# Four-layer hybrid transformer with causal, biased and gated token-selection attention

A Trainium2 kernel in raw Bass, and a series of changes to it. Each change is traced through the code, then its result is given.

The kernel loops over eight batch items with `nc.Fori(0, B)`; in each trip every engine but the sync engine runs its own instruction queue through the four entries of `LAYERS`. The tensor engine writes products and transposes into two rings of four PSUM banks, `ps_s` and `ps_t`. Most `ps_s` banks are emptied by the vector engine and most `ps_t` banks by the scalar engine, and the counters `s_full`, `s_used`, `t_full` and `t_used` order filling and emptying by slot number. GpSimd masks queries, splits keys into two parts, scales probabilities and computes inverse deviations, each step with its own semaphore. The first layer's input for the next batch item is prepared during the current trip, and a barrier clears the counters between trips.

## The inputs

The reference program's inputs, by name, type and shape:

~~~text
L0_attn_a_x: float32 [8, 512, 256]
L0_attn_a_Wq: float32 [256, 256]
L0_attn_a_Wk: float32 [256, 256]
L0_attn_a_Wv: float32 [256, 256]
L0_attn_a_Wo: float32 [256, 256]
L0_attn_b_w_qkv: float32 [3072, 256]
L0_attn_b_w_out: float32 [256, 1024]
L0_attn_b_rel_bias: float32 [511, 16]
L0_ffn_Wg: float32 [256, 1]
L0_ffn_Wq: float32 [256, 256]
L0_ffn_Wk: float32 [256, 256]
L0_ffn_Wv: float32 [256, 256]
L0_ffn_Wo: float32 [256, 256]
~~~

## The kernel

This version passes the check below. Parts that the changes do not touch are left out, as marked.

~~~python
from contextlib import ExitStack
import concourse.bass as bass
from concourse import mybir
F32 = mybir.dt.float32
F32R = mybir.dt.float32r
BF16 = mybir.dt.bfloat16
ALU = mybir.AluOpType
ACT = mybir.ActivationFunctionType
P = 128
B, T, D = 8, 512, 256
NT, NC = T // P, D // P
H = 16
DH = D // H
DB = 64
CAP = T // 2
NS = CAP // P
GAP = 32
NG = H // 4
REL = 2 * 256 - 1
BAND = T + (NT - 1) * P
BANDS = 3
EPS = 1e-5
FAR = 1e30
SB = 4
CAUSAL, BIASED, FFN = "causal", "biased", "ffn"
LAYERS = (CAUSAL, FFN, BIASED, FFN)
class Ring:
    def __init__(self):
        self.n = 0
    def take(self):
        self.n += 1
        return self.n - 1
HELD = {CAUSAL: 4, BIASED: 3, FFN: 8}
AHEAD = {CAUSAL: 3, BIASED: 3, FFN: 6}
MASK_AHEAD = {CAUSAL: 2, FFN: 3}
NORM_LAG = {CAUSAL: 1, BIASED: 1, FFN: 3}
PT_HELD = {CAUSAL: 5, BIASED: 3, FFN: 6}
Q_HELD = {CAUSAL: 4, BIASED: 4, FFN: 8}
GROUP = {CAUSAL: 4, BIASED: 2, FFN: 4}
TURN_FIRST = (BIASED,)
NEXT_TURNS = (3, 5, 7, 9)
def layer_steps(l):
    for what, n in attention_steps(LAYERS[l]):
        yield what, n
        if l == len(LAYERS) - 1 and what == "scores" and n in NEXT_TURNS:
            yield "next_turn", NEXT_TURNS.index(n)
# ... lines 47 to 72 left out
def hybrid_kernel(nc, x_in, wqk_a, wv_a, wo_a, w_b, wo_b, band_in, wg_f, wq_f, wk_f, wv_f, wo_f,
                  cos_in, sin_in, head_mask_in, out):
    with ExitStack() as ctx:
        def sb(name, shape, dt=F32):
            return ctx.enter_context(nc.sbuf_tensor(name, shape, dt))
        def sem(name):
            return ctx.enter_context(nc.semaphore(name))
# ... lines 80 to 118 left out
        PT = sb("PT", [P, 5 * 10 * P])
# ... lines 120 to 140 left out
        KT = xn[:, :, :].rearrange("p (c t) d -> p c (t d)", c=2)
        Qmf = Vb[:, :, :, :].rearrange("p r (e u) n -> p (r e) (u n)", e=2)
        KTf = KT[:, 0, :].rearrange("p (c n) -> p c n", c=2)
        ps_s = ctx.enter_context(nc.psum_tensor("ps_s", [P, SB, T], F32))
        ps_t = ctx.enter_context(nc.psum_tensor("ps_t", [P, SB, T], F32))
# ... lines 146 to 155 left out
        stats_done = sem("stats_done")
        mv_done = sem("mv_done")
        veps_done = sem("veps_done")
        rstd_done = sem("rstd_done")
        xn_done = sem("xn_done")
        x_done = sem("x_done")
        swap_done = sem("swap_done")
        partner_done = sem("partner_done")
        rope_done = sem("rope_done")
        mask_done = sem("mask_done")
        peak_done = sem("peak_done")
        exp_done = sem("exp_done")
        rtotal_done = sem("rtotal_done")
# ... lines 169 to 182 left out
        NL = len(LAYERS)
        NHEADS = NL * H
        heads_before = [l * H for l in range(NL)]
        W_EARLY, W_LATE, CONSTS = 11 * 16, 2 * 16, 10
        def turned_by_vector(layer, k):
            return layer is FFN or layer is CAUSAL and k < 2
# ... lines 189 to 221 left out
        NSS, NTS = s_ring.n, t_ring.n
# ... lines 223 to 230 left out
        def s_bank(n):
            return ps_s[:, n % SB, :]
        def t_bank(n):
            return ps_t[:, n % SB, :]
        def widths(layer):
            return {CAUSAL: [P * (q + 1) for q in range(NT)], BIASED: [T] * NT, FFN: [CAP] * NS}[layer]
# ... lines 237 to 241 left out
        def unit(l, h, q):
            w = widths(LAYERS[l])
            o = (h % HELD[LAYERS[l]]) * sum(w) + sum(w[:q])
            return probs[:, o:o + w[q]]
        def pt(l, h, k):
            layer = LAYERS[l]
            if layer is FFN:
                o = (h % PT_HELD[layer]) * NS * CAP + k * CAP
                return PT[:, o:o + CAP]
            if layer is BIASED:
                o = (h % PT_HELD[layer]) * NT * T + k * T
                return PT[:, o:o + T]
            starts = [0, 4 * P, 7 * P, 9 * P, 10 * P]
            o = (h % PT_HELD[layer]) * starts[-1] + starts[k]
            return PT[:, o:o + starts[k + 1] - starts[k]]
        mask_before = {l: sum(H for k in range(l) if LAYERS[k] is not BIASED) for l in range(NL)}
        NMASK = sum(H for k in LAYERS if k is not BIASED)
        ffn_no = {l: sum(1 for k in range(l) if LAYERS[k] is FFN) for l in range(NL)}
        NF = 2
        xv = x_in.rearrange("b (t p) d -> b p t d", p=P)
        ov = out.rearrange("b (t p) d -> b p t d", p=P)
        def s_slot(n):
            if n >= SB:
                nc.tensor.wait_ge(s_used, n - SB + 1)
            return s_bank(n)
        def t_slot(n):
            if n >= SB:
                nc.tensor.wait_ge(t_used, n - SB + 1)
            return t_bank(n)
        def product(o, pairs):
            for i, (w, r) in enumerate(pairs):
                last = nc.tensor.matmul(o, w, r, start=(i == 0), stop=(i == len(pairs) - 1))
            return last
        def normalise(dve, which, src, dst, i):
            v = nc.vector
            tiles = range(2 * i, 2 * i + 2)
            k = 2 * norm_no[which] + i + 1
            for t in tiles:
                last = v.bn_stats(stats[:, t, :], src[:, t, :])
            last.then_inc(stats_done, 1)
            dve.wait_ge(stats_done, k)
            for t in tiles:
                last = v.bn_aggr(mv[:, t, :], stats[:, t, :])
            last.then_inc(mv_done, 1)
            dve.wait_ge(mv_done, k)
            v.tensor_scalar(veps[:, 2 * i:2 * i + 2], mv[:, 2 * i:2 * i + 2, 1], EPS, None,
                            ALU.add).then_inc(veps_done, 1)
            dve.wait_ge(rstd_done, k)
            for t in tiles:
                last = v.tensor_scalar(dst[:, t, :], src[:, t, :], mv[:, t, 0:1], rstd[:, t:t + 1],
                                       ALU.subtract, ALU.mult)
            last.then_inc(xn_done, 1)
        def inverse_deviations(pool, which):
            for i in range(2):
                pool.wait_ge(veps_done, 2 * norm_no[which] + i + 1)
                nc.gpsimd.tensor_tensor(rstd[:, 2 * i:2 * i + 2], veps[:, 2 * i:2 * i + 2], pow_half[:, 0:2],
                                        ALU.pow).then_inc(rstd_done, 1)
        def transpose_input(pe, which, key, src):
            for i in range(2):
                pe.wait_ge(xn_done, 2 * norm_no[which] + i + 1)
                for c in range(NC):
                    n = slots[key, "xT"][c]
                    o = t_slot(n) if i == 0 else t_bank(n)
                    for t in range(2 * i, 2 * i + 2):
                        last = nc.tensor.transpose(o[:, t * P:(t + 1) * P], src[:, t, c * P:(c + 1) * P], ident[:])
                    if i == 1:
                        last.then_inc(t_full, 1)
        def move_input(act, key):
            for c in range(NC):
                act.wait_ge(t_full, slots[key, "xT"][c] + 1)
                nc.scalar.activation(xnT[:, c, :], t_bank(slots[key, "xT"][c]), ACT.Copy).then_inc(t_used, 1)
        def project_qk(pe, which, tiles):
            pe.wait_ge(t_used, slots[which, "xT"][-1] + 1)
            for t in tiles:
                product(t_slot(slots[which, "qk"][t]), [(xnT[:, c, t * P:(t + 1) * P], wqk[:, c, :])
                                                        for c in range(NC)]).then_inc(t_full, 1)
        def move_qk(act, which, tiles):
            for t in tiles:
                n = slots[which, "qk"][t]
                act.wait_ge(t_full, n + 1)
                nc.scalar.activation(qk_next[:, t, :], t_bank(n), ACT.Copy).then_inc(t_used, 1)
        def rotate(dve, which):
            v = nc.vector
            for t in range(NT):
                dve.wait_ge(t_used, slots[which, "qk"][t] + 1)
                sw = qk_next[:, t, :].rearrange("p (a h e two) -> p a h e two", a=2, h=H, two=2)
                dst = partner[:, t, :].rearrange("p (a h e two) -> p a h e two", a=2, h=H, two=2)
                st = sin_t[:, t].rearrange("p a (e two) -> p a e two", two=2)
                for a in range(2):
                    for odd in range(2):
                        last = v.tensor_tensor(dst[:, a, :, :, odd], sw[:, a, :, :, 1 - odd],
                                               st[:, a:a + 1, :, odd].to_broadcast([P, H, DH // 2]), ALU.mult)
                last.then_inc(swap_done, 1)
            for t in range(NT):
                src = qk_next[:, t, :].rearrange("p (a h d) -> p a h d", a=2, h=H)
                dve.wait_ge(swap_done, t + 1)
                for a in range(2):
                    last = v.tensor_tensor(src[:, a], src[:, a], cos_t[:, t, a:a + 1, :].to_broadcast([P, H, DH]),
                                           ALU.mult)
                last.then_inc(partner_done, 1)
        def add_partners(pool):
            for t in range(NT):
                pool.wait_ge(partner_done, t + 1)
                nc.gpsimd.tensor_tensor(qk_next[:, t, :], qk_next[:, t, :], partner[:, t, :],
                                        ALU.add).then_inc(rope_done, 1)
        def project_v(pe, which, i):
            o = t_slot(slots[which, "v"][i])
            for j in range(2):
                t = 2 * i + j
                last = product(o[:, j * D:(j + 1) * D], [(xnT[:, c, t * P:(t + 1) * P], wva[:, c, :]) for c in range(NC)])
            last.then_inc(t_full, 1)
        def move_v(act, which, i):
            n = slots[which, "v"][i]
            act.wait_ge(t_full, n + 1)
            nc.scalar.activation(Vpad[:, 2 * i:2 * i + 2, :, 0:DH],
                                 t_bank(n).rearrange("p (t h d) -> p t h d", t=2, h=H), ACT.Copy).then_inc(t_used, 1)
        def turn_qk(pe, which, c):
            o = t_slot(slots[which, "qkT", c])
            pe.wait_ge(rope_done, NT)
            for t in range(NT):
                last = nc.tensor.transpose(o[:, t * P:(t + 1) * P], qk_next[:, t, c * P:(c + 1) * P], ident[:])
            last.then_inc(t_full, 1)
        def move_turned(act, which, c):
            n = slots[which, "qkT", c]
            act.wait_ge(t_full, n + 1)
            nc.scalar.activation(QTa[:, c, :] if c < 2 else KTa[:, c - 2, :], t_bank(n), ACT.Copy).then_inc(t_used, 1)
        with nc.Block() as first:
            @first.sync
            def _(sp):
                sp.dma_start(xin[:], xv[0]).then_inc(x_loaded, 16)
                for dst, src in ((wqk, wqk_a), (cos_t, cos_in), (sin_t, sin_in), (wva, wv_a), (head_mask, head_mask_in),
                                 (woa, wo_a), (wg, wg_f), (wqf, wq_f), (wkf, wk_f), (wvf, wv_f), (wof, wo_f)):
                    sp.dma_start(dst[:], src).then_inc(w_early, 16)
                sp.dma_start(wb[:], w_b).then_inc(w_late, 16)
                sp.dma_start(wob[:], wo_b).then_inc(w_late, 16)
                sp.sem_inc(x_stored, 16)
                sp.wait_ge(w_early, W_EARLY)
            @first.gpsimd
            def _(pool):
                g = nc.gpsimd
                steps = [0]
                def then(ins):
                    steps[0] += 1
                    ins.then_inc(const_step, 1)
                    pool.wait_ge(const_step, steps[0])
                then(g.memset(ident[:], 0.0))
                g.affine_select(out=ident[:], in_=ident[:], compare_op=ALU.not_equal, fill=1.0, base=0,
                                pattern=[[-1, P]], channel_multiplier=1).then_inc(consts, 1)
                then(g.memset(hide[:], 0.0))
                g.affine_select(out=hide[:, T - P:T], in_=hide[:, T - P:T], compare_op=ALU.is_ge, fill=FAR, base=0,
                                pattern=[[-1, P]], channel_multiplier=1).then_inc(consts, 1)
                then(g.memset(before[:], 1.0))
                g.affine_select(out=before[:], in_=before[:], compare_op=ALU.is_gt, fill=0.0, base=0,
                                pattern=[[1, P]], channel_multiplier=-1).then_inc(consts, 1)
                g.memset(ones[:], 1.0).then_inc(consts, 1)
                g.memset(pow_half[:], -0.5).then_inc(consts, 1)
                g.memset(Vpad[:], 0.0).then_inc(consts, 1)
                g.memset(Vf[:], 0.0).then_inc(consts, 1)
                g.iota(slot_row[:], pattern=[[1, CAP]], base=0, channel_multiplier=0,
                       allow_small_or_imprecise_dtypes=True).then_inc(consts, 1)
                for s in range(NS):
                    g.iota(slot_col[:, s:s + 1], pattern=[[1, 1]], base=P * s, channel_multiplier=1,
                           allow_small_or_imprecise_dtypes=True).then_inc(consts, 1)
                pool.wait_ge(consts, CONSTS)
        with nc.Block() as start:
            @start.vector
            def _(dve):
                dve.wait_ge(x_loaded, 16)
                for i in range(2):
                    normalise(dve, "first", xin, xn_next, i)
                rotate(dve, "first")
            @start.gpsimd
            def _(pool):
                inverse_deviations(pool, "first")
                add_partners(pool)
            @start.tensor
            def _(pe):
                transpose_input(pe, "first", "first", xn_next)
                project_qk(pe, "first", range(NT))
                for i in range(2):
                    project_v(pe, "first", i)
                for c in range(4):
                    turn_qk(pe, "first", c)
            @start.scalar
            def _(act):
                move_input(act, "first")
                move_qk(act, "first", range(NT))
                for i in range(2):
                    move_v(act, "first", i)
                for c in range(4):
                    move_turned(act, "first", c)
        nc.all_engine_barrier(sems_to_clear=batch_sems)
        with nc.Fori(0, B) as it:
            with nc.Block(no_gpsimd_drain=True) as block:
                @block.sync
                def _(sp):
                    def load_band(n):
                        sp.dma_start(band[:, n % BANDS, :], band_in[n]).then_inc(band_loaded[n % BANDS], 16)
                    for n in range(BANDS):
                        load_band(n)
                    sp.wait_ge(s_used, slots[0, "y"][-1] + 1)
                    sp.dma_start(xin[:], xv[(it + 1) % B]).then_inc(x_loaded, 16)
                    for n in range(BANDS, H):
                        sp.wait_ge(s_used, slots[LAYERS.index(BIASED), "scores", n - BANDS][-1] + 1)
                        load_band(n)
                    sp.wait_ge(x_done, 1)
                    sp.dma_start(ov[it], x[:]).then_inc(x_stored, 16)
                @block.gpsimd
                def _(pool):
                    g = nc.gpsimd
                    for l, layer in enumerate(LAYERS):
                        if l == NL - 1:
                            inverse_deviations(pool, "next")
                        if l > 0:
                            inverse_deviations(pool, l)
                        if l == NL - 1:
                            add_partners(pool)
                        for what, n in layer_steps(l):
                            if what == "mask":
                                if n == 0 and layer is FFN:
                                    pool.wait_ge(t_used, slots[l, "q"][1] + 1)
                                if n >= Q_HELD[layer]:
                                    pool.wait_ge(s_full, slots[l, "scores", n - Q_HELD[layer]][-1] + 1)
                                src = QTa[:, n // 8, :] if layer is CAUSAL else QTf[:, n // 8, :]
                                dst = Qm[:, n % 4, :] if layer is CAUSAL else Qmf[:, n % 8, :]
                                g.tensor_scalar(dst, src, head_mask[:, n % 8:n % 8 + 1], 1.0, ALU.mult,
                                                ALU.mult).then_inc(mask_done, 1)
                            if what == "pair":
                                pool.wait_ge(t_used, slots[l, "pair", n][1] + 1)
                                for e in range(2):
                                    g.tensor_scalar(Kparts[:, n % 2, e, 0, :], KT[:, e, :], 1.0, 1.0, ALU.mult,
                                                    ALU.mult).then_inc(k_high_done, 1)
                                for e in range(2):
                                    pool.wait_ge(k_high_done, 2 * n + e + 1)
                                    last = g.tensor_tensor(Kparts[:, n % 2, e, 1, :], KT[:, e, :],
                                                           Kparts[:, n % 2, e, 0, :].bitcast(F32), ALU.subtract)
                                last.then_inc(k_parts_done, 1)
                            if what == "norm":
                                h = n
                                pool.wait_ge(rtotal_done, heads_before[l] + h + 1)
                                for q in range(len(widths(layer))):
                                    last = g.tensor_scalar(unit(l, h, q), unit(l, h, q), rtotal[:, h % 8, q:q + 1], 1.0,
                                                           ALU.mult, ALU.mult)
                                last.then_inc(norm_done, 1)
                @block.scalar
                def _(act):
                    a = nc.scalar
                    def full(n):
                        act.wait_ge(t_full, n + 1)
                    def exps(l, h):
                        layer = LAYERS[l]
                        for q in range(len(widths(layer))):
                            slot = slots[l, "scores", h][0 if layer is FFN else q]
                            if layer is BIASED:
                                if q == 0:
                                    act.wait_ge(peak_done, h + 1)
                            elif layer is CAUSAL or q == 0:
                                act.wait_ge(s_used, slot + 1)
                            a.activation(unit(l, h, q), unit(l, h, q), ACT.Exp, bias=peak[:, h % 8, q:q + 1],
                                         scale=1.0 if layer is BIASED else -1.0,
                                         accum_out=total[:, h % 8, q:q + 1]).then_inc(exp_done, 1)
                    for l, layer in enumerate(LAYERS):
# ... lines 504 to 507 left out
                        if layer is FFN:
                            act.wait_ge(logit_done, ffn_no[l] + 1)
                            a.activation(gate[:], z[:], ACT.Exp, scale=-1.0).then_inc(sig_exp_done, 1)
                            if l == NL - 1:
# ... lines 512 to 514 left out
                            full(n)
                            a.activation(xgT, t_bank(n).rearrange("p (c n) -> p c n", c=NC), ACT.Copy).then_inc(t_used, 1)
                            if l == NL - 1:
                                move_v(act, "next", 1)
                            for m in range(2):
                                n = slots[l, "q"][m]
                                full(n)
                                a.activation(QTf[:, m, :], t_bank(n)[:, 0:CAP], ACT.Copy,
                                             scale=-float(DH) ** -0.5).then_inc(t_used, 1)
                            n = slots[l, "k"]
                            full(n)
                            a.activation(KTf, t_bank(n).rearrange("p (c n) -> p c n", c=2), ACT.Copy).then_inc(t_used, 1)
                        for what, n in layer_steps(l):
                            if what == "pair":
                                _, ks, vs = slots[l, "pair", n]
                                full(ks)
                                if n > 0:
                                    act.wait_ge(k_parts_done, n)
                                for e in range(2):
                                    for half in range(2):
                                        last = a.activation(KT[half * DB:(half + 1) * DB, e, :],
                                                            t_bank(ks)[e * DB:(e + 1) * DB, :], ACT.Copy)
                                last.then_inc(t_used, 1)
                                full(vs)
                                if n >= 4:
                                    act.wait_ge(s_full, slots[l, "values", n - 4] + 1)
                                a.activation(Vb[:, n % 4], t_bank(vs).rearrange("p (t n) -> p t n", t=NT),
                                             ACT.Copy).then_inc(t_used, 1)
# ... lines 543 to 546 left out
                            if what == "turn" and any(ring == "t" for ring, _ in slots[l, "turn", n]):
                                old = n - PT_HELD[layer]
                                if old >= 0:
                                    act.wait_ge(s_full, slots[l, "values", old // GROUP[layer]] + 1)
                                for k, (ring, m) in enumerate(slots[l, "turn", n]):
                                    if ring == "t":
# ... lines 553 to 555 left out
                        if layer is FFN:
                            n = slots[l, "o"]
                            full(n)
                            a.activation(of, t_bank(n).rearrange("p (s n) -> p s n", s=NS), ACT.Copy).then_inc(t_used, 1)
                @block.vector
                def _(dve):
                    v = nc.vector
                    def full(n):
                        dve.wait_ge(s_full, n + 1)
                    def layer_norm(l, i):
                        dve.wait_ge(s_used, slots[l - 1, "y"][i] + 1)
                        normalise(dve, l, x, xn, i)
                        if LAYERS[l] is FFN:
                            dve.wait_ge(xn_done, 2 * norm_no[l] + i + 1)
                            for t in range(2 * i, 2 * i + 2):
                                last = v.tensor_tensor_reduce(out=logit_products[:, t, :], in0=xn[:, t, :], in1=wg[:],
                                                              scale=1.0, scalar=0.0, op0=ALU.mult, op1=ALU.add,
                                                              accum_out=z[:, t:t + 1])
                            if i == 1:
                                last.then_inc(logit_done, 1)
                    for l, layer in enumerate(LAYERS):
                        if layer is FFN:
# ... lines 578 to 583 left out
                            full(n)
                            v.tensor_copy(gate_row[:], s_bank(n)).then_inc(s_used, 1)
                            dve.wait_ge(s_used, n + 1)
                            for t in range(NT):
                                own = slice(t * P, (t + 1) * P)
# ... lines 589 to 598 left out
                            full(cn)
                            v.tensor_copy(rank[:], s_bank(cn)[:, 0:NT]).then_inc(s_used, 1)
                            dve.wait_ge(s_used, cn + 1)
                            for t in range(NT):
                                last = v.tensor_scalar(pick[:, t, :], slot_row[:], rank[:, t:t + 1], None, ALU.is_equal)
                            last.then_inc(pick_done, 1)
                            full(rn)
                            for s in range(NS):
                                last = v.scalar_tensor_tensor(out=spread[:, s, :], in0=s_bank(rn),
                                                              scalar=slot_col[:, s:s + 1], in1=gate_row[:],
                                                              op0=ALU.is_equal, op1=ALU.mult)
                            last.then_inc(s_used, 1)
                            if l == NL - 1:
                                rotate(dve, "next")
# ... lines 613 to 616 left out
                        def inverse(h):
                            dve.wait_ge(exp_done, units_before[l] + (h + 1) * len(widths(layer)))
                            w = len(widths(layer))
                            v.reciprocal(rtotal[:, h % 8, 0:w], total[:, h % 8, 0:w]).then_inc(rtotal_done, 1)
                        for what, n in layer_steps(l):
# ... lines 622 to 636 left out
                            if what == "scores":
# ... lines 638 to 642 left out
                                for q, w in enumerate(widths(layer)):
# ... lines 644 to 658 left out
                                    if layer is not FFN or q == NS - 1:
                                        last.then_inc(s_used, 1)
                                if layer is BIASED:
                                    dve.wait_ge(s_used, slots[l, "scores", n][-1] + 1)
                                    v.tensor_scalar(peak[:, n % 8, :], peak[:, n % 8, :], -1.0, None,
                                                    ALU.mult).then_inc(peak_done, 1)
                            if what == "norm":
                                inverse(n)
                            if what == "turn" and any(ring == "s" for ring, _ in slots[l, "turn", n]):
                                old = n - PT_HELD[layer]
                                if old >= 0:
                                    dve.wait_ge(s_full, slots[l, "values", old // GROUP[layer]] + 1)
                                for k, (ring, m) in enumerate(slots[l, "turn", n]):
                                    if ring == "s":
# ... lines 673 to 678 left out
                                        lo = k * P if layer is CAUSAL else 0
                                        v.tensor_copy(dst, s_bank(m)[:, lo:T]).then_inc(s_used, 1)
                            if what == "values":
                                m = slots[l, "values", n]
                                full(m)
                                dst = {CAUSAL: OTa, BIASED: OTb, FFN: OTf}[layer][:, n, :]
                                v.tensor_copy(dst, s_bank(m)[:, 0:CAP if layer is FFN else T]).then_inc(s_used, 1)
                        if l == NL - 2:
                            dve.wait_ge(x_loaded, it * 16 + 32)
                            for i in range(2):
                                normalise(dve, "next", xin, xn_next, i)
                        for i in range(NT // 2):
                            n = slots[l, "y"][i]
                            full(n)
                            if l == 0:
                                dve.wait_ge(x_stored, it * 16 + 16)
                            last = v.tensor_tensor(x[:, 2 * i:2 * i + 2, :], (xin if l == 0 else x)[:, 2 * i:2 * i + 2, :],
                                                   s_bank(n).rearrange("p (t d) -> p t d", t=2), ALU.add)
                            last.then_inc(s_used, 1)
                            if l < NL - 1:
                                layer_norm(l + 1, i)
                    dve.wait_ge(s_used, slots[NL - 1, "y"][-1] + 1)
                    dve.sem_inc(x_done, 1)
                @block.tensor
                def _(pe):
                    te = nc.tensor
                    def s_ready(n):
                        pe.wait_ge(s_used, n + 1)
                    def t_ready(n):
                        pe.wait_ge(t_used, n + 1)
                    for l, layer in enumerate(LAYERS):
                        if layer is BIASED:
# ... lines 711 to 715 left out
                        if layer is FFN:
                            f = ffn_no[l]
                            pe.wait_ge(gate_done, f + 1)
                            o = s_slot(slots[l, "row"])
                            for t in range(NT):
                                last = te.transpose(o[:, t * P:(t + 1) * P], gate[:, t:t + 1].to_broadcast([P, P]), ident[:])
                            last.then_inc(s_full, 1)
                            if l == NL - 1:
                                project_qk(pe, "next", range(2, NT))
                            pe.wait_ge(above_done, f + 1)
                            cn, rn = slots[l, "rank"]
                            o = s_slot(cn)
# ... lines 728 to 739 left out
                            if l == NL - 1:
                                project_v(pe, "next", 0)
                            pe.wait_ge(pick_done, f + 1)
                            o = t_slot(slots[l, "gather"])
                            for c in range(NC):
                                last = product(o[:, c * CAP:(c + 1) * CAP], [(xn[:, t, c * P:(c + 1) * P], pick[:, t, :])
                                                                             for t in range(NT)])
                            last.then_inc(t_full, 1)
                            if l == NL - 1:
                                project_v(pe, "next", 1)
                            t_ready(slots[l, "gather"])
                            for m in range(2):
                                product(t_slot(slots[l, "q"][m])[:, 0:CAP],
                                        [(wqf[:, c, m * P:(m + 1) * P], xgT[:, c, :]) for c in range(NC)]).then_inc(t_full, 1)
                            o = t_slot(slots[l, "k"])
                            for m in range(2):
                                last = product(o[:, m * CAP:(m + 1) * CAP],
                                               [(wkf[:, c, m * P:(m + 1) * P], xgT[:, c, :]) for c in range(NC)])
                            last.then_inc(t_full, 1)
                            o = s_slot(slots[l, "v"])
                            for s in range(NS):
# ... lines 761 to 764 left out
                            s_ready(slots[l, "v"])
                        for what, n in layer_steps(l):
                            if what == "pair":
                                if n == 0:
                                    pe.wait_ge(w_late, W_LATE)
                                qs, ks, vs = slots[l, "pair", n]
                                product(s_slot(qs), [(wb[:, c, 0, n * P:(n + 1) * P], xnT[:, c, :])
                                                     for c in range(NC)]).then_inc(s_full, 1)
                                product(t_slot(ks), [(wb[:, c, 1, n * P:(n + 1) * P], xnT[:, c, :])
                                                     for c in range(NC)]).then_inc(t_full, 1)
                                o = t_slot(vs)
                                for t in range(NT):
                                    last = product(o[:, t * P:(t + 1) * P],
                                                   [(xnT[:, c, t * P:(t + 1) * P], wb[:, c, 2, n * P:(n + 1) * P])
                                                    for c in range(NC)])
                                last.then_inc(t_full, 1)
                            if what == "next_turn":
                                turn_qk(pe, "next", n)
                            if what == "scores":
                                if layer is BIASED:
                                    s_ready(slots[l, "pair", n // 2][0])
                                    pe.wait_ge(k_parts_done, n // 2 + 1)
                                else:
                                    pe.wait_ge(mask_done, mask_before[l] + n + 1)
                                    keys = KTa[:, n // 8, :] if layer is CAUSAL else KTf[:, n // 8, :]
                                for q, w in enumerate(widths(layer)):
                                    m = slots[l, "scores", n][0 if layer is FFN else q]
                                    if layer is FFN:
# ... lines 793 to 804 left out
                            if what == "turn":
                                pe.wait_ge(norm_done, heads_before[l] + n + 1)
                                for k, (ring, m) in enumerate(slots[l, "turn", n]):
                                    o = s_slot(m) if ring == "s" else t_slot(m)
# ... lines 809 to 812 left out
                                    for q, i in blocks:
                                        at = (i * CAP if layer is FFN else 0) + q * P
                                        last = te.transpose(o[:, at:at + P], unit(l, n, q)[:, i * P:(i + 1) * P],
                                                            ident[:])
                                    last.then_inc(s_full if ring == "s" else t_full, 1)
                            if what == "values":
                                size = GROUP[layer]
# ... lines 820 to 822 left out
                                    if m:
                                        (s_ready if ring == "s" else t_ready)(m[-1])
                                m = slots[l, "values", n]
                                o = s_slot(m)
                                if layer is BIASED:
                                    t_ready(slots[l, "pair", n][2])
                                rows = P // size
                                for k in range(NS if layer is FFN else NT):
                                    for e, h in enumerate(heads):
                                        lo = k * P if layer is CAUSAL else 0
                                        hi = CAP if layer is FFN else T
                                        w = Vb[:, n % 4, k, e * DB:(e + 1) * DB] if layer is BIASED else (Vf if layer is FFN else Vpad)[:, k, h, :]
                                        last = te.matmul(o[e * rows:(e + 1) * rows, lo:hi], w, pt(l, h, k), start=(k == 0),
                                                         stop=(k == (NS if layer is FFN else NT) - 1))
                                last.then_inc(s_full, 1)
                        s_ready(slots[l, "values", H // GROUP[layer] - 1])
                        if layer is FFN:
                            o = t_slot(slots[l, "o"])
                            for s in range(NS):
                                last = product(o[:, s * D:(s + 1) * D],
                                               [(OTf[:, g, s * P:(s + 1) * P], wof[:, g, :]) for g in range(NG)])
                            last.then_inc(t_full, 1)
                            t_ready(slots[l, "o"])
                        for i in range(NT // 2):
                            o = s_slot(slots[l, "y"][i])
                            for j in range(2):
                                cols = slice((2 * i + j) * P, (2 * i + j + 1) * P)
                                if layer is FFN:
                                    pairs = [(spread[:, s, cols], of[:, s, :]) for s in range(NS)]
                                elif layer is CAUSAL:
                                    pairs = [(OTa[:, g, cols], woa[:, g, :]) for g in range(NG)]
                                else:
                                    pairs = [(OTb[:, m, cols], wob[:, m, :]) for m in range(H * DB // P)]
                                last = product(o[:, j * D:(j + 1) * D], pairs)
                            last.then_inc(s_full, 1)
            nc.all_engine_barrier(sems_to_clear=batch_sems)
        with nc.Block() as end:
            @end.sync
            def _(sp):
                sp.wait_ge(x_stored, 16 * (B + 1))
                sp.wait_ge(x_loaded, 16 * (B + 1))
def kernel(L0_attn_a_x, L0_attn_a_Wq, L0_attn_a_Wk, L0_attn_a_Wv, L0_attn_a_Wo, L0_attn_b_w_qkv, L0_attn_b_w_out,
# ... lines 865 to 868 left out
    def chunks(w):
        w = np.asarray(w)
        return np.ascontiguousarray(w.reshape(-1, P, w.shape[-1]).transpose(1, 0, 2))
    def gapped(w):
        w = np.asarray(w)
        g = np.zeros((H, GAP, D), w.dtype)
        g[:, :DH] = w.reshape(H, DH, D)
        return chunks(g.reshape(H * GAP, D))
# ... lines 877 to 908 left out
    aps = [nc.dram_tensor(k, a.shape, mybir.dt.from_np(a.dtype), kind="ExternalInput").ap() for k, a in ins.items()]
    out = nc.dram_tensor("out", (B, T, D), F32, kind="ExternalOutput").ap()
# ... lines 911 to 914 left out
~~~

## The check

Each version is built for the chip and then run in the instruction-level simulator with its race detector on. The run must end, and the outputs must be finite and agree with the reference within bounds. A version can fail by a data race (a PSUM bank conflict among them), a semaphore race, a deadlock, NaN or inf, wrong values, a read of memory that it has not written, or a refusal by the build. The simulator fills memory that was never written with NaN and refuses most reads of bytes that still belong to an earlier tile.

## Change 1, to the kernel above

~~~diff
--- before.py
+++ after.py
@@ -272,7 +272,7 @@
             for i, (w, r) in enumerate(pairs):
                 last = nc.tensor.matmul(o, w, r, start=(i == 0), stop=(i == len(pairs) - 1))
             return last
-        def normalise(dve, which, src, dst, i):
+        def moments(dve, which, src, i):
             v = nc.vector
             tiles = range(2 * i, 2 * i + 2)
             k = 2 * norm_no[which] + i + 1
@@ -286,6 +286,10 @@
             dve.wait_ge(mv_done, k)
             v.tensor_scalar(veps[:, 2 * i:2 * i + 2], mv[:, 2 * i:2 * i + 2, 1], EPS, None,
                             ALU.add).then_inc(veps_done, 1)
+        def normalise(dve, which, src, dst, i):
+            v = nc.vector
+            tiles = range(2 * i, 2 * i + 2)
+            k = 2 * norm_no[which] + i + 1
             dve.wait_ge(rstd_done, k)
             for t in tiles:
                 last = v.tensor_scalar(dst[:, t, :], src[:, t, :], mv[:, t, 0:1], rstd[:, t:t + 1],
@@ -408,6 +412,8 @@
             def _(dve):
                 dve.wait_ge(x_loaded, 16)
                 for i in range(2):
+                    moments(dve, "first", xin, i)
+                for i in range(2):
                     normalise(dve, "first", xin, xn_next, i)
                 rotate(dve, "first")
             @start.gpsimd
@@ -473,9 +479,9 @@
                                                     ALU.mult).then_inc(k_high_done, 1)
                                 for e in range(2):
                                     pool.wait_ge(k_high_done, 2 * n + e + 1)
-                                    last = g.tensor_tensor(Kparts[:, n % 2, e, 1, :], KT[:, e, :],
-                                                           Kparts[:, n % 2, e, 0, :].bitcast(F32), ALU.subtract)
-                                last.then_inc(k_parts_done, 1)
+                                    g.tensor_tensor(Kparts[:, n % 2, e, 1, :], KT[:, e, :],
+                                                    Kparts[:, n % 2, e, 0, :].bitcast(F32),
+                                                    ALU.subtract).then_inc(k_parts_done, 1)
                             if what == "norm":
                                 h = n
                                 pool.wait_ge(rtotal_done, heads_before[l] + h + 1)
@@ -529,7 +535,7 @@
                                 _, ks, vs = slots[l, "pair", n]
                                 full(ks)
                                 if n > 0:
-                                    act.wait_ge(k_parts_done, n)
+                                    act.wait_ge(k_parts_done, 2 * n)
                                 for e in range(2):
                                     for half in range(2):
                                         last = a.activation(KT[half * DB:(half + 1) * DB, e, :],
@@ -563,7 +569,6 @@
                     def full(n):
                         dve.wait_ge(s_full, n + 1)
                     def layer_norm(l, i):
-                        dve.wait_ge(s_used, slots[l - 1, "y"][i] + 1)
                         normalise(dve, l, x, xn, i)
                         if LAYERS[l] is FFN:
                             dve.wait_ge(xn_done, 2 * norm_no[l] + i + 1)
@@ -686,6 +691,8 @@
                         if l == NL - 2:
                             dve.wait_ge(x_loaded, it * 16 + 32)
                             for i in range(2):
+                                moments(dve, "next", xin, i)
+                            for i in range(2):
                                 normalise(dve, "next", xin, xn_next, i)
                         for i in range(NT // 2):
                             n = slots[l, "y"][i]
@@ -696,6 +703,10 @@
                                                    s_bank(n).rearrange("p (t d) -> p t d", t=2), ALU.add)
                             last.then_inc(s_used, 1)
                             if l < NL - 1:
+                                dve.wait_ge(s_used, n + 1)
+                                moments(dve, l + 1, x, i)
+                        if l < NL - 1:
+                            for i in range(2):
                                 layer_norm(l + 1, i)
                     dve.wait_ge(s_used, slots[NL - 1, "y"][-1] + 1)
                     dve.sem_inc(x_done, 1)
@@ -768,10 +779,10 @@
                                 if n == 0:
                                     pe.wait_ge(w_late, W_LATE)
                                 qs, ks, vs = slots[l, "pair", n]
+                                product(t_slot(ks), [(wb[:, c, 1, n * P:(n + 1) * P], xnT[:, c, :])
+                                                     for c in range(NC)]).then_inc(t_full, 1)
                                 product(s_slot(qs), [(wb[:, c, 0, n * P:(n + 1) * P], xnT[:, c, :])
                                                      for c in range(NC)]).then_inc(s_full, 1)
-                                product(t_slot(ks), [(wb[:, c, 1, n * P:(n + 1) * P], xnT[:, c, :])
-                                                     for c in range(NC)]).then_inc(t_full, 1)
                                 o = t_slot(vs)
                                 for t in range(NT):
                                     last = product(o[:, t * P:(t + 1) * P],
@@ -783,7 +794,7 @@
                             if what == "scores":
                                 if layer is BIASED:
                                     s_ready(slots[l, "pair", n // 2][0])
-                                    pe.wait_ge(k_parts_done, n // 2 + 1)
+                                    pe.wait_ge(k_parts_done, n + 1)
                                 else:
                                     pe.wait_ge(mask_done, mask_before[l] + n + 1)
                                     keys = KTa[:, n // 8, :] if layer is CAUSAL else KTf[:, n // 8, :]
~~~

The change splits `normalise` into `moments` and `normalise`, runs both halves' `moments` first, counts `k_parts_done` per half of a pair, and issues the `ks` product before the `qs` one. Two things are to be checked: whether each wait on `k_parts_done` covers the `Kparts` and `KT` halves that its engine then touches, and whether the writes to `x` have completed before `moments` and `normalise` read them.

Each pair `n` issues two subtracts on GpSimd, each with `.then_inc(k_parts_done, 1)`. GpSimd's queue is strict FIFO, so the count is `2 * n + e + 1` once half `e` is done, and `pool.wait_ge(k_high_done, 2 * n + e + 1)` puts the copy that reads the same half of `KT` before it. The scalar engine refills `KT` after a count of `2 * n`, which is both halves of pairs 0 to `n - 1`. Score head `n` is half `n % 2` of pair `n // 2`, and `2 * (n // 2) + n % 2 + 1` equals `n + 1`, the tensor engine's value. Both waits cover their halves.

The add into `x` carries `.then_inc(s_used, 1)` for bank `n`, and `dve.wait_ge(s_used, n + 1)` stands before `moments(dve, l + 1, x, i)`. The two `layer_norm` calls come after both of these waits, so all four tiles are written. Every `normalise` loop follows `moments` for both halves, so `veps_done` reaches each value GpSimd waits for and `rstd_done` follows.

Verdict: it passes the check.

Result: the version passed the check.

## Change 2, to the kernel above

~~~diff
--- before.py
+++ after.py
@@ -563,7 +563,6 @@
                     def full(n):
                         dve.wait_ge(s_full, n + 1)
                     def layer_norm(l, i):
-                        dve.wait_ge(s_used, slots[l - 1, "y"][i] + 1)
                         normalise(dve, l, x, xn, i)
                         if LAYERS[l] is FFN:
                             dve.wait_ge(xn_done, 2 * norm_no[l] + i + 1)
~~~

The change removes the vector engine's wait on `s_used` at the head of `layer_norm`, so `normalise` follows directly on the residual add. Two things are to be checked: whether the add's write to `x` has completed before `bn_stats` reads it, and whether the waits left inside `normalise` order its last read of `x` after that write.

In the vector engine's loop the residual add writes `x[:, 2 * i:2 * i + 2, :]` and its `last.then_inc(s_used, 1)` marks its completion. The next call is `layer_norm(l + 1, i)`, which now enters `normalise(dve, l, x, xn, i)` at once. Its first instruction is `v.bn_stats(stats[:, t, :], src[:, t, :])` with `t` equal to `2 * i`, a tile the add has just written. The waits ahead of the add, `full(n)` and for layer 0 the one on `x_stored`, count other engines' work. The Trainium skill's page "VectorE: DVE Perf Modes" states that the drain between two Vector instructions does not make a same-engine read-after-write safe. Nothing orders this read after the add's write.

The later read of `x`, the `v.tensor_scalar` with `ALU.subtract`, follows `dve.wait_ge(stats_done, k)`, which counts an instruction behind the add in the strict FIFO queue. That read is ordered. The unordered `bn_stats` comes first, already at layer 0 with `i = 0`: a data race on `x`.

Verdict: it fails with a data race.

Result: the version failed with a data race.

~~~text
RaceCondition: Single-core race (core 0)
READ(x) without proper synchronization with prior op WRITE(x) which is DVE instruction #219, but this READ is only synchronized with DVE instructions through #218.
Prior Instruction I-1669 : DVE TensorTensor wait:S[x_stored]>=R[DVE_tmp_1666] out=[dt.float32@x_set:[[1024, 128], [1, 512]]] in=[dt.float32@xin_set:[[1024, 128], [1, 512]], dt.float32@ps_s_set:[[2048, 128], [1, 512]]] op=AluOpType.add  update:S[s_used]++1
Current Instruction I-1670 : DVE BNStats out=[dt.float32@stats_set:[[24, 128], [1, 6]]] in=[dt.float32@x_set:[[1024, 128], [1, 256]]] 
~~~

## Change 3, to the kernel above

~~~diff
--- before.py
+++ after.py
@@ -835,25 +835,32 @@
                                         last = te.matmul(o[e * rows:(e + 1) * rows, lo:hi], w, pt(l, h, k), start=(k == 0),
                                                          stop=(k == (NS if layer is FFN else NT) - 1))
                                 last.then_inc(s_full, 1)
-                        s_ready(slots[l, "values", H // GROUP[layer] - 1])
+                        def sums(o, parts, count, before_last=None):
+                            for k in range(count):
+                                if k == count - 1 and before_last is not None:
+                                    s_ready(before_last)
+                                for j in range(2):
+                                    w, r = parts(j, k)
+                                    last = te.matmul(o[:, j * D:(j + 1) * D], w, r, start=(k == 0 and j == 0),
+                                                     stop=(k == count - 1 and j == 1))
+                            return last
+                        groups = H // GROUP[layer]
+                        last_group = slots[l, "values", groups - 1]
+                        s_ready(slots[l, "values", groups - 2])
                         if layer is FFN:
-                            o = t_slot(slots[l, "o"])
-                            for s in range(NS):
-                                last = product(o[:, s * D:(s + 1) * D],
-                                               [(OTf[:, g, s * P:(s + 1) * P], wof[:, g, :]) for g in range(NG)])
-                            last.then_inc(t_full, 1)
+                            sums(t_slot(slots[l, "o"]), lambda s, g: (OTf[:, g, s * P:(s + 1) * P], wof[:, g, :]), NG,
+                                 last_group).then_inc(t_full, 1)
                             t_ready(slots[l, "o"])
                         for i in range(NT // 2):
                             o = s_slot(slots[l, "y"][i])
-                            for j in range(2):
-                                cols = slice((2 * i + j) * P, (2 * i + j + 1) * P)
-                                if layer is FFN:
-                                    pairs = [(spread[:, s, cols], of[:, s, :]) for s in range(NS)]
-                                elif layer is CAUSAL:
-                                    pairs = [(OTa[:, g, cols], woa[:, g, :]) for g in range(NG)]
-                                else:
-                                    pairs = [(OTb[:, m, cols], wob[:, m, :]) for m in range(H * DB // P)]
-                                last = product(o[:, j * D:(j + 1) * D], pairs)
+                            def tokens(j):
+                                return slice((2 * i + j) * P, (2 * i + j + 1) * P)
+                            if layer is FFN:
+                                last = sums(o, lambda j, s: (spread[:, s, tokens(j)], of[:, s, :]), NS)
+                            else:
+                                heads, w = (OTa, woa) if layer is CAUSAL else (OTb, wob)
+                                last = sums(o, lambda j, g: (heads[:, g, tokens(j)], w[:, g, :]), groups,
+                                            last_group if i == 0 else None)
                             last.then_inc(s_full, 1)
             nc.all_engine_barrier(sems_to_clear=batch_sems)
         with nc.Block() as end:
~~~

The change interleaves the two column halves of each output projection under one `start` and one `stop`, and delays the wait for the last `values` group until the final term. Two things are to be checked: whether the second half's first matmul overwrites rather than adds to old PSUM contents, and whether every slice of `OTa`, `OTb` and `OTf` is complete before a matmul reads it.

A bank holds 512 fp32 columns, and the halves `o[:, j * D:(j + 1) * D]` are two times 256 of them. With `start=(k == 0 and j == 0)` one matmul per bank carries the flag, and its 128 output partitions span all four quadrants. The Trainium skill's page "PSUM — Partial Sum Buffer" states that this clears the written-bits of the whole 2 KiB bank there, and that a matmul without the flag overwrites where the bit is clear and adds where it is set. Matmuls run in program order, so half `j = 1` overwrites at `k = 0` and adds afterwards.

`groups` is 4 for `CAUSAL` and `FFN` and 8 for `BIASED`, one per term of the sums that read `OTa`, `OTb` or `OTf`. The vector engine copies `values` step `k` into slice `k` with `.then_inc(s_used, 1)`. `s_ready(slots[l, "values", groups - 2])` covers slices 0 to `groups - 2`, and `s_ready(before_last)` precedes the final term of `o`, or of `y` at `i == 0`, which `i == 1` follows. The last `values` matmuls are issued earlier, so the copy awaited needs nothing from the open sum.

Verdict: it passes the check.

Result: the version passed the check.

## Change 4, to the kernel above

~~~diff
--- before.py
+++ after.py
@@ -159,7 +159,6 @@
         rstd_done = sem("rstd_done")
         xn_done = sem("xn_done")
         x_done = sem("x_done")
-        swap_done = sem("swap_done")
         partner_done = sem("partner_done")
         rope_done = sem("rope_done")
         mask_done = sem("mask_done")
@@ -324,17 +323,14 @@
             v = nc.vector
             for t in range(NT):
                 dve.wait_ge(t_used, slots[which, "qk"][t] + 1)
+                src = qk_next[:, t, :].rearrange("p (a h d) -> p a h d", a=2, h=H)
                 sw = qk_next[:, t, :].rearrange("p (a h e two) -> p a h e two", a=2, h=H, two=2)
                 dst = partner[:, t, :].rearrange("p (a h e two) -> p a h e two", a=2, h=H, two=2)
                 st = sin_t[:, t].rearrange("p a (e two) -> p a e two", two=2)
                 for a in range(2):
                     for odd in range(2):
-                        last = v.tensor_tensor(dst[:, a, :, :, odd], sw[:, a, :, :, 1 - odd],
-                                               st[:, a:a + 1, :, odd].to_broadcast([P, H, DH // 2]), ALU.mult)
-                last.then_inc(swap_done, 1)
-            for t in range(NT):
-                src = qk_next[:, t, :].rearrange("p (a h d) -> p a h d", a=2, h=H)
-                dve.wait_ge(swap_done, t + 1)
+                        v.tensor_tensor(dst[:, a, :, :, odd], sw[:, a, :, :, 1 - odd],
+                                        st[:, a:a + 1, :, odd].to_broadcast([P, H, DH // 2]), ALU.mult)
                 for a in range(2):
                     last = v.tensor_tensor(src[:, a], src[:, a], cos_t[:, t, a:a + 1, :].to_broadcast([P, H, DH]),
                                            ALU.mult)
~~~

The change removes `swap_done` and merges the two loops of `rotate`, so each tile's cosine multiplies follow its sine multiplies with no wait between. Two things are to be checked: whether the sine multiplies have finished reading `qk_next` before the cosine multiplies overwrite it in place, and whether `partner_done` covers the writes to `partner` that `add_partners` reads.

For tile `t` the four sine multiplies read `sw`, a view of `qk_next[:, t, :]`; the one with `a = 0`, `odd = 0` reads the odd elements of the first half. The cosine multiply with `a = 0` writes all 256 elements of that half in place through `src[:, a]`. Between them the vector engine now has no wait. The wait ahead of the sine multiplies, on `t_used`, counts the scalar engine's move into `qk_next`, not a vector instruction. From tile 0 of the first `rotate` onward, the overwrite is unordered against the reads: a data race on the storage of `qk_next`. Between two Vector instructions with no semaphore, the Trainium skill's page "VectorE: DVE Perf Modes" measures stale reads after writes, not overwritten sources; what is broken here is the race detector's rule.

`last.then_inc(partner_done, 1)` sits on the tile's second cosine multiply. All four writes to `partner` stand before it in the strict FIFO queue, and `add_partners` waits for `t + 1`. That place holds, but the overwrite precedes it.

Verdict: it fails with a data race.

Result: the version failed with a data race.

~~~text
RaceCondition: Single-core race (core 0)
WRITE(PT) without proper synchronization with prior op READ(PT) which is DVE instruction #15, but this WRITE is only synchronized with DVE instructions through #14.
Prior Instruction I-129 : DVE TensorTensor wait:S[t_used]>=3 out=[dt.float32@probs_set+4096:[[6144, 128], [2, 128]]] in=[dt.float32@PT_set+4097:[[6400, 128], [2, 128]], dt.float32@sin_t_set:[[128, 128], [0, 16], [2, 8]]] op=AluOpType.mult 
Current Instruction I-133 : DVE TensorTensor out=[dt.float32@PT_set+4096:[[6400, 128], [1, 256]]] in=[dt.float32@PT_set+4096:[[6400, 128], [1, 256]], dt.float32@cos_t_set:[[128, 128], [0, 16], [1, 16]]] op=AluOpType.mult 
~~~
